# A change to a kernel

A Trainium2 kernel in Tile for eight cores. Each change is traced through the code before it is run; then its result is given, and at the end why.

## The inputs

From the reference program:

~~~python
kernel_name = 'mk_adaln_d1_jaxref_r8_700f6c'
~~~

The reference program's inputs, by name, type and shape, before any split over the cores:

~~~text
L0_attn_hidden_states: bfloat16 [4, 1024, 128]
L0_attn_Wqkv: bfloat16 [384, 128]
L0_attn_bqkv: bfloat16 [384]
L0_attn_Wd: bfloat16 [128, 128]
L0_attn_bd: bfloat16 [128]
L0_ffn_Wq: bfloat16 [512, 128]
L0_ffn_keys: bfloat16 [4, 128, 2, 64]
L0_ffn_down_embed: bfloat16 [2048, 128]
L0_ffn_up_embed: bfloat16 [2048, 128]
L0_ffn_Wg: bfloat16 [512, 128]
L0_ffn_Wu: bfloat16 [512, 128]
L0_ffn_Wd: bfloat16 [128, 512]
L0_c: bfloat16 [4, 128]
L0_wmod: bfloat16 [128, 768]
~~~

## The kernel

This version passes the check below. Parts that the changes do not touch are left out, as marked.

~~~python
import math
import numpy as np
import ml_dtypes
import concourse.bass as bass
import concourse.tile as tile
from concourse import mybir
from concourse.kernels.custom_comms.mesh import tile_mesh_allgather_device, tile_mesh_alltoall_device
BF = mybir.dt.bfloat16
F32 = mybir.dt.float32
U32 = mybir.dt.uint32
Alu = mybir.AluOpType
Act = mybir.ActivationFunctionType
AX = mybir.AxisListType
GRP = [list(range(8))]
NF = 15
def input_shard_spec():
    return {}
def _consts():
    cols = {}
    parts = []
    pos = 0
    def put(name, arr):
        nonlocal pos
        a = np.zeros((128, arr.shape[1]), np.float32)
        a[: arr.shape[0]] = arr
        cols[name] = (pos, arr.shape[1])
        parts.append(a)
        pos += arr.shape[1]
# ... lines 29 to 32 left out
    put("iota", np.tile(np.arange(128, dtype=np.float32)[None], (128, 1)))
# ... lines 34 to 39 left out
    for hh in range(4):
# ... lines 41 to 46 left out
    put("neg", np.tile(np.where(np.arange(32)[None] < loc[:, None], 0.0, -1e30), (1, 8)))
    put("cmask", np.where(np.arange(128)[None] > np.arange(128)[:, None], -1e30, 0.0))
    t = np.arange(1024, dtype=np.float32)
    C, S = np.cos(t), np.sin(t)
    Tq = np.zeros((128, 1024))
    Tk = np.zeros((128, 1024))
    sc = 8.0 ** -0.5
    for hh in range(4):
# ... lines 55 to 72 left out
    cb = np.concatenate(parts, 1)
# ... lines 74 to 87 left out
def kernel(tc, ins, outs):
# ... lines 89 to 91 left out
    cb_np, CC, arr_np = _consts()
    NCB = cb_np.shape[1]
    cbd = nc.inline_tensor(cb_np, name="cbtab")
# ... lines 95 to 99 left out
    clk = {"T": 0.0, "V": 0.0, "A": 0.0, "G": 0.0, "-": 0.0}
    def cost(e, op, a, k):
# ... lines 102 to 107 left out
        if e == "T":
            q = a[1].shape[0] <= 32
            return max(0.012, n / 4800) if q else max(0.025, n / 1200)
        if e == "A":
            return 0.06 + n / 1200
        if e == "G":
            return 0.1 + n / 500
        return 0.06 + n / (1700 if n > 600 else 960)
    class Px:
        def __init__(self, eng, e):
            self.eng, self.e = eng, e
        def __getattr__(self, op):
            f, e = getattr(self.eng, op), self.e
            def call(*a, **k):
                if cur[0] is None:
                    return f(*a, **k)
                cur[0].pend.append((e, cost(e, op, a, k), lambda: f(*a, **k)))
            return call
    V, A, G_, T_ = Px(nc.vector, "V"), Px(nc.scalar, "A"), Px(nc.gpsimd, "G"), Px(nc.tensor, "T")
    def defer(fn, wait=0.0):
        if cur[0] is None:
            fn()
        else:
            cur[0].pend.append(("-", wait, fn))
    def mm(o, l, r, start=True, stop=True, **k):
        return T_.matmul(o, l, r, start=start, stop=stop, skip_group_check=True, **k)
    sp_cm = tc.sbuf_pool(name="main", bufs=1)
    sp = sp_cm.__enter__()
    cb = sp.tile([128, NCB], BF, name="cb")
    arr = sp.tile([128, 576], BF, name="arr")
    wqkv = sp.tile([128, 3, 128], BF, name="wqkv")
    bqkv = sp.tile([128, 3], BF, name="bqkv")
    wmod = sp.tile([128, 768], BF, name="wmod")
    call = sp.tile([4, 128], BF, name="call")
    cown = sp.tile([128, 1], BF, name="cown")
    xres = sp.tile([128, 4, 128], BF, name="xres")
    wd_n = sp.tile([128, 128], BF, name="wd_n")
    bd = sp.tile([1, 128], BF, name="bd")
    rla = tc.sbuf_pool(name="rolla", bufs=2)
    ra = rla.__enter__()
    rl = tc.sbuf_pool(name="roll", bufs=2)
    rp = rl.__enter__()
    x_sb = rp.tile([128, 8, 128], BF, name="x_sb", tag="SW")
    xn = rp.tile([128, 8, 128], BF, name="xn", tag="SW")
    down_n = rp.tile([128, 16, 128], BF, name="down_n", tag="Q", bufs=1)
    stg = rp.tile([128, 32, 128], BF, name="stg", tag="Y", bufs=1)
    wq_n, keys_n, wg_n, wu_n, wdf_n = (stg[:, 4 * k : 4 * k + 4, :] for k in range(5))
    up_n = sp.tile([128, 16, 128], BF, name="up_n")
    def C(name, rows=128, a=0, n=None):
        p, w = CC[name]
        return cb[0:rows, p + a : p + a + (w if n is None else n)]
    c0 = CC["Tq"][0]
# ... lines 160 to 166 left out
    nc.scalar.dma_start(out=cb[:, c0:NCB], in_=cbd[:, c0:NCB])
# ... lines 168 to 181 left out
    ident = C("ident")
    iota = C("iota")
    hT = sp.tile([128, 1024], BF, name="hT")
    QF = [sp.tile([128, 1024], BF, name=f"QF{g}") for g in range(2)]
    KF = [sp.tile([128, 1024], BF, name=f"KF{g}") for g in range(2)]
    AV = [sp.tile([128, 64], BF, name=f"AV{i}") for i in range(8)]
    Ep = sp.tile([128, 4, 8, 2, 32], BF, name="Ep")
    dInit = sp.tile([128, 8, 72], BF, name="dInit")
    ones = sp.tile([128, 1], BF, name="ones")
    nc.vector.memset(ones[:], 1.0)
    ones1 = sp.tile([1, 128], BF, name="ones1")
    nc.vector.memset(ones1[:], 1.0)
    nhalf = sp.tile([128, 8], F32, name="nhalf")
    nc.gpsimd.memset(nhalf[:], -0.5)
    send = [sp.tile([64, 8, 32], BF, name=f"send{t}") for t in range(4)]
    recv = [sp.tile([64, 8, 32], BF, name=f"recv{t}") for t in range(4)]
    modv = sp.tile([128, 2], F32, name="modv")
    MOD = sp.tile([128, 512], F32, name="MOD")
    wdT = sp.tile([64, 2, 128], BF, name="wdT")
    BIAS = sp.tile([128, 128], F32, name="BIAS")
    fl3 = lambda t: t.rearrange("p a b -> p (a b)")
    def silu_small(dst, src, shape, tagn):
        th = sp.tile(shape, F32, name="th" + tagn)
        A.activation(th[:], src, Act.Tanh, scale=0.5)
        V.tensor_scalar(th[:], th[:], 1.0, 0.5, Alu.add, Alu.mult)
        V.tensor_tensor(dst, th[:], src, Alu.mult)
    pcm = tc.psum_pool(name="ps", bufs=1)
    pp = pcm.__enter__()
    state = {"lanes": False, "mutex": set()}
    free = ["w"]
    flags = set()
    def S4(nm="S"):
        return pp.tile([128, 4, 512], F32, name=nm, tag="S")
    def TF(nm="TF", shape=(128, 8, 64), dt=F32):
        return pp.tile(list(shape), dt, name=nm, tag="TF")
    def TU(nm="TU", shape=(128, 8, 32), dt=F32):
        return pp.tile(list(shape), dt, name=nm, tag="TU")
    def RAt(nm="RA", shape=(128, 128), dt=F32):
        return pp.tile(list(shape), dt, name=nm, tag="RA")
    def Wt(nm="w", shape=(128, 512), dt=F32, tag=None):
        if tag is None:
            tag = "w"
            if state["lanes"]:
                tag = free.pop(0)
                state["pb"] = tag
        return pp.tile(list(shape), dt, name=nm, tag=tag)
    def rel(b):
        defer(lambda: free.append(b))
    def relp():
        if "pb" in state:
            rel(state.pop("pb"))
    scown = sp.tile([128, 1], BF, name="scown")
    st = sp.tile([128, 8, 6], F32, name="st")
    mv = sp.tile([128, 8, 2], F32, name="mv")
    rstd = sp.tile([128, 8], F32, name="rstd")
    WA = sp.tile([128, 576], BF, name="WA")
    BA = sp.tile([128, 4], F32, name="BA")
    prod = sp.tile([128, 2, 512], BF, name="prod")
    dE = sp.tile([128, 8, 8], F32, name="dE")
    Vs = sp.tile([128, 64, 8], F32, name="Vs")
    gate = {}
    sqs = []
    def stats(c):
        ns = range(c * 4, c * 4 + 4)
        for n in ns:
            nc.vector.bn_stats(st[:, n, :], x_sb[:, n, :])
        for n in ns:
            nc.vector.bn_aggr(mv[:, n, :], st[:, n, :])
        r = slice(c * 4, c * 4 + 4)
        nc.vector.tensor_scalar(rstd[:, r], mv[:, r, 1], 1e-5, None, Alu.add)
        gate["pool"] = nc.gpsimd.tensor_tensor(rstd[:, r], rstd[:, r], nhalf[:, r], Alu.pow)
# ... lines 253 to 271 left out
    def lnorm(c):
        tp = (TF, TU)[c]("tp", (128, 512), BF)
        for n in range(c * 4, c * 4 + 4):
            gate["dve"] = nc.vector.tensor_scalar(xn[:, n, :], x_sb[:, n, :], mv[:, n, 0:1], rstd[:, n : n + 1], Alu.subtract, Alu.mult)
            gate["pe"] = nc.tensor.transpose(tp[:, (n % 4) * 128 : (n % 4) * 128 + 128], xn[:, n, :], ident)
        gate["act"] = nc.scalar.activation(hT[:, c * 512 : c * 512 + 512], tp[:], Act.Identity, bias=modv[:, 0:1], scale=modv[:, 1:2])
    def feats(c):
        cs = slice(c * 512, c * 512 + 512)
        fps = S4("fp") if c == 0 else None
        alt = (TF, TU, RAt, Wt)
        sq4 = rp.tile([128, 4, 512], BF, name="sq4", tag=("XB", "SW")[c], bufs=1 + c)
        for g in range(2):
            for a, (F, T) in enumerate(((QF, "Tq"), (KF, "Tk"))):
                o = a * 2 + g
                fp = fps[:, o, :] if c == 0 else alt[o]("fp", (128, 512))[:]
                mm(fp, WA[:, o * 128 : o * 128 + 128], hT[:, cs])
                if a == 0:
                    nc.vector.scalar_tensor_tensor(F[g][:, cs], fp, BA[:, o : o + 1], C(T)[:, cs], Alu.add, Alu.mult)
                else:
                    fa = rp.tile([128, 512], BF, name="fa", bufs=3)
                    nc.scalar.activation(fa[:], fp, Act.Identity, bias=BA[:, o : o + 1])
                    nc.vector.tensor_tensor(F[g][:, cs], fa[:], C(T)[:, cs], Alu.mult)
                k = a * 2 + g
                sq = sq4[:, k, :]
                if a == 0:
                    nc.scalar.activation(sq, F[g][:, cs], Act.Square)
                else:
                    nc.vector.tensor_tensor(sq, F[g][:, cs], F[g][:, cs], Alu.mult)
                sqs.append((k, c, sq))
    def diagv(c):
        while not free:
            yield 1
        bk = free.pop(0)
        vp = Wt("vp", (128, 4, 64), tag=bk)
        for n in range(4):
            mm(vp[:, n, :], hT[:, (c * 4 + n) * 128 : (c * 4 + n) * 128 + 128], WA[:, 512:576], start=(n == 0))
        A.copy(fl3(Vs[:, c * 32 : c * 32 + 32, :]), fl3(vp[:]))
        rel(bk)
        yield 1
        while not free:
            yield 1
        bk = free.pop(0)
        dg = Wt("dg", (128, 32), tag=bk)
        for g in range(2):
            cs = slice(c * 512, c * 512 + 512)
            V.tensor_tensor(prod[:, g, :], QF[g][:, cs], KF[g][:, cs], Alu.mult)
            for i in range(4):
                k = i * 128
                mm(dg[:, i * 8 + g : i * 8 + 8 : 2], prod[:, g, k : k + 128], C("bones"), start=(g == 0 and i == 0))
        r = slice(c * 4, c * 4 + 4)
        A.activation(fl3(dE[:, r, :]), dg[:], Act.Exp)
        rel(bk)
        V.tensor_tensor(
            dInit[:, r, 0:64].rearrange("p i (h c) -> p i h c", c=8),
            Vs[:, c * 32 : c * 32 + 32, :].rearrange("p (i h) c -> p i h c", i=4),
            dE[:, r, :].unsqueeze(3).to_broadcast([128, 4, 8, 8]),
            Alu.mult,
        )
        defer(lambda: dvd.add(c))
        yield 1
    def guard():
        nm = sp.tile([128, 2], F32, name="nm")
        np_ = S4("np")
        for k, c, sq in sqs:
            mm(np_[32 * k : 32 * k + 32, c, :], C("nq" if k < 2 else "nk"), sq)
        for c in range(2):
            nc.vector.tensor_reduce(nm[:, c : c + 1], np_[:, c, :], axis=AX.X, op=Alu.max)
        nmb = sp.tile([128, 1], BF, name="nmb")
        nc.vector.tensor_tensor(nmb[:], nm[:, 0:1], nm[:, 1:2], Alu.max)
        row = RAt("nrow")
        mm(row[0:1, :], nmb[:], ident)
        rs = sp.tile([1, 128], F32, name="nrs")
        nc.vector.tensor_copy(rs[:], row[0:1, :])
        pr = sp.tile([1, 64], F32, name="npr")
        nc.vector.tensor_tensor(pr[:], rs[:, 0:64], rs[:, 64:128], Alu.mult)
        pm1 = sp.tile([1, 1], F32, name="npm")
        nc.vector.reduce_max(pm1[:], pr[:], axis=AX.X)
        fl = sp.tile([1, 1], mybir.dt.int32, name="nfl")
        nc.vector.tensor_scalar(fl[:], pm1[:], 1000000.0, None, Alu.min)
        rv = nc.values_load(fl[0:1, 0:1], engines=[mybir.EngineType.PE, mybir.EngineType.DVE], min_val=0, max_val=1000000)
        with tc.If(rv > 5625):
            mt = [rp.tile([128, 128], BF, name=f"mt{g}", tag="SW") for g in range(2)]
            for g in range(2):
                nc.vector.memset(mt[g][:], 0.0)
            t2 = rp.tile([128, 128], F32, name="gt", tag="XB", bufs=1)
            m2 = sp.tile([128, 2], F32, name="m2")
            for i in range(8):
                qs = slice(i * 128, i * 128 + 128)
                for g in range(2):
                    for hh in range(4):
                        r = slice(32 * hh, 32 * hh + NF)
                        s_ = S4("sg")
                        sv = s_[:, 0:2, :].rearrange("p a b -> p (a b)")
                        n = (i + 1) * 128
                        for a in range(0, n, 512):
                            w = min(512, n - a)
                            mm(sv[:, a : a + w], QF[g][r, qs], KF[g][r, a : a + w])
                        nc.vector.tensor_tensor(t2[:], sv[:, n - 128 : n], C("cmask"), Alu.add)
                        nc.vector.reduce_max(m2[:, 0:1], t2[:], axis=AX.X)
                        if i:
                            nc.vector.reduce_max(m2[:, 1:2], sv[:, 0 : n - 128], axis=AX.X)
                            nc.vector.tensor_tensor(m2[:, 0:1], m2[:, 0:1], m2[:, 1:2], Alu.max)
                        nc.vector.tensor_scalar(mt[g][:, 32 * hh + 14 : 32 * hh + 15], m2[:, 0:1], -1.0, None, Alu.mult)
                    mp = RAt("mp")
                    mm(mp[:], mt[g][:], ident)
                    nc.vector.tensor_tensor(QF[g][:, qs], QF[g][:, qs], mp[:], Alu.add)
    def packed(c):
        ep = S4("ep")
        for hh in range(4):
            mm(ep[:, hh, 0:256], ident, C("neg"))
        for i in range(4):
            for g in range(2):
                for hh in range(4):
                    r = slice(32 * hh, 32 * hh + NF)
                    for s in range(4):
                        sl = slice((c * 4 + i) * 128 + 32 * s, (c * 4 + i) * 128 + 32 * s + 32)
                        o = (i * 2 + g) * 32
                        mm(ep[32 * s : 32 * s + 32, hh, o : o + 32], QF[g][r, sl], KF[g][r, sl], start=False)
        yield 1
        for hp in range(2):
            A.activation(
                Ep[:, hp * 2 : hp * 2 + 2, c * 4 : c * 4 + 4].rearrange("p h b c d -> p h (b c d)"), ep[:, hp * 2 : hp * 2 + 2, 0:256], Act.Exp
            )
        yield 1
        for hp in range(2):
            V.reduce_sum(
                dZ[:, hp * 2 : hp * 2 + 2, c * 4 : c * 4 + 4, :].rearrange("p h i g -> p h (i g)"),
                Ep[:, hp * 2 : hp * 2 + 2, c * 4 : c * 4 + 4].rearrange("p h i g d -> p h (i g) d"),
                axis=AX.X,
            )
        yield 1
        ready.add(c)
    ETs, TPs, done, ready, dvd = {}, {}, set(), set(), set()
    dZ = sp.tile([128, 4, 8, 2], F32, name="dZ")
    def scores(i):
        while i >= 4 and not (("c", i - 4) in flags and ("t", i - 4) in flags):
            yield 1
        ETs[i] = ET = ra.tile([128, i + 1, 8, 128], BF, name=f"ET{i}", tag=f"ET{i % 4}", bufs=1)
        qs = slice(i * 128, i * 128 + 128)
        for j0 in range(0, i + 1, 4):
            nj = min(4, i + 1 - j0)
            for g in range(2):
                s4 = S4("s_")
                for jj in range(nj):
                    for hh in range(4):
                        r = slice(32 * hh, 32 * hh + NF)
                        js = slice((j0 + jj) * 128, (j0 + jj) * 128 + 128)
                        mm(s4[:, hh, jj * 128 : jj * 128 + 128], KF[g][r, js], QF[g][r, qs], start=(jj == 0))
                yield 1
                for hh in range(4):
                    A.activation(
                        ET[:, j0 : j0 + nj, hh * 2 + g, :], s4[:, hh, 0 : nj * 128].rearrange("p (j q) -> p j q", q=128), Act.Exp
                    )
                    if hh == 1 and nj > 2:
                        yield 1
                yield 1
        done.add(i)
    def tphase(i):
        while i not in done or i // 4 not in ready or i // 4 not in dvd:
            yield 1
        ET = ETs[i]
        PT = (TF, TU)[i % 2]
# ... lines 434 to 437 left out
        Z = PT("Z", (128, 8))
# ... lines 439 to 448 left out
        Zi = ra.tile([128, 8], F32, name="Zi", bufs=4)
        V.reciprocal(Zi[:], Z[:])
        F = ra.tile([128, 8, 32], BF, name="F0")
        FT = ra.tile([128, 8, 32], BF, name="FT0")
# ... lines 453 to 460 left out
        FTT = ra.tile([128, 8, 64], BF, name="FTT1")
# ... lines 462 to 464 left out
        for k in range(1, 6):
# ... lines 466 to 479 left out
            if k == 5:
                TT = ra.tile([128, 8, 32], BF, name="T5", bufs=4)
                V.tensor_tensor(TT[:], pa[:, :, 32:64], FTT[:, :, 32:64], Alu.add)
                break
            new = ra.tile([128, 8, 64], BF, name=f"FTT{k + 1}") if k > 1 else FTT
            nxt = ra.tile([128, 8, 32], BF, name=f"F{k}")
# ... lines 486 to 499 left out
        TPs[i] = TT, Zi
        flags.add(("t", i))
    def chain(i):
        while i not in TPs:
            yield 1
        ET, (TT, Zi) = ETs[i], TPs[i]
        RA = RAt("RA", (128, 256))
        mm(RA[:, 0:64], ident, dInit[:, i, 0:64])
        for j in range(i):
            for h in range(8):
                mm(RA[:, h * 8 : h * 8 + 8], ET[:, j, h, :], AV[j][:, h * 8 : h * 8 + 8], start=False)
        for s in range(4):
            r = slice(32 * s, 32 * s + 32)
            if s:
                for h in range(8):
                    mm(RA[r, h * 8 : h * 8 + 8], ET[0 : 32 * s, i, h, 32 * s : 32 * s + 32], AV[i][0 : 32 * s, h * 8 : h * 8 + 8], start=False)
            R = ra.tile([128, 64], BF, name="R")
            V.tensor_tensor(
                R[r, :].rearrange("p (h c) -> p h c", c=8),
                RA[r, 0:64].rearrange("p (h c) -> p h c", c=8),
                Zi[r, :].unsqueeze(2).to_broadcast([32, 8, 8]),
                Alu.mult,
            )
            yield 1
            for h in range(8):
                mm(RA[r, 64 + h * 8 : 72 + h * 8], TT[r, h, :], R[r, h * 8 : h * 8 + 8], start=(h == 0))
            V.tensor_copy(AV[i][r, :], RA[r, 64:128])
            yield 1
        mm(RA[0:64, 128:256], AV[i][:], ident)
        V.tensor_copy(fl3(send[i // 2][:, (i % 2) * 4 : (i % 2) * 4 + 4, :]), RA[0:64, 128:256])
        if i % 2 == 1:
            defer(lambda: tile_mesh_alltoall_device(tc, recv[i // 2][:], send[i // 2][:], replica_groups=GRP))
            yield 1
            lanes.append(Lane([ffn(i // 2)], clk["V"] + 5.0, 0.3 + 0.1 * (i // 2)))
        yield 1
        flags.add(("c", i))
    def run(g):
        for _ in g:
            pass
    keysT = sp.tile([128, 4, 128], BF, name="keysT")
    downT = sp.tile([128, 16, 128], BF, name="downT")
    wgT = sp.tile([128, 4, 128], BF, name="wgT")
    wuT = sp.tile([128, 4, 128], BF, name="wuT")
    wdfT = sp.tile([128, 4, 128], BF, name="wdfT")
    wdfull = sp.tile([128, 128], BF, name="wdfull")
    Wc = sp.tile([128, 1024], BF, name="Wc")
    bvb = sp.tile([128, 128], BF, name="bvb")
    xb = sp.tile([128, 4, 128], F32, name="xb")
    gaT, sbT, cbT, gbT = (MOD[:, k * 128 : k * 128 + 128] for k in range(4))
    def prep():
        while not free:
            yield 1
        sc4 = sp.tile([4, 128], F32, name="sc4")
        silu_small(sc4[:], call[:], [4, 128], "b")
        sc3 = sp.tile([4, 3, 128], BF, name="sc3")
        scr = sp.tile([4, 128], F32, name="scr")
# ... lines 556 to 563 left out
        scT = sp.tile([128, 3, 4], BF, name="scT")
# ... lines 565 to 569 left out
        mods = sp.tile([4, 768], F32, name="mods")
        for c, (lo, hi) in enumerate(((0, 512), (512, 768))):
            m4 = Wt("m4")
            for n in range(3):
                mm(m4[0:4, 0 : hi - lo], scT[:, n, :], wmod[:, lo:hi], start=(n == 0), stop=(n == 2))
            A.copy(mods[:, lo:hi], m4[0:4, 0 : hi - lo])
            relp()
# ... lines 577 to 579 left out
        mexp = sp.tile([4, 512], F32, name="mexp")
        mabs = sp.tile([4, 128], F32, name="mabs")
        sgn = sp.tile([4, 128], F32, name="sgn")
        for src, dst in ((256, 0), (640, 384)):
# ... lines 584 to 594 left out
        oneB = sp.tile([4, 128], F32, name="oneB")
        G_.tensor_copy(oneB[:], C("oneB", 4))
        me = Wt("me")
        mm(me[:], oneB[:], mexp[:])
        A.copy(MOD[:], me[:])
        relp()
# ... lines 601 to 603 left out
        def tgrp(dst, srcs):
            t1 = Wt("t1", (128, 1024), BF)
            for n, sr in enumerate(srcs):
                T_.transpose(t1[:, n * 128 : n * 128 + 128], sr, ident)
            A.copy(dst, t1[:, 0 : len(srcs) * 128])
        for a in range(4):
            tgrp(fl3(downT[:, a * 4 : a * 4 + 4, :]), [down_n[:, a * 4 + n, :] for n in range(4)])
            relp()
            yield 1
# ... lines 613 to 634 left out
        t1 = Wt("t1", (128, 1024), BF)
        T_.transpose(t1[:, 0:128], wd_n[:], ident)
        T_.transpose(t1[0:64, 128:256], wd_n[:, 0:64], ident)
        T_.transpose(t1[0:64, 256:384], wd_n[:, 64:128], ident)
        A.copy(wdfull[:], t1[:, 0:128])
        A.copy(fl3(wdT[:]), t1[0:64, 128:384])
# ... lines 641 to 644 left out
        for p in range(2):
            wcp = Wt("wcp")
            for h in range(4):
                r = slice(64 * p, 64 * p + 64)
                mm(wcp[:, h * 128 : h * 128 + 128], wq_n[r, h, :], keysT[r, h, :], start=(h == 0))
            A.copy(Wc[:, p * 512 : p * 512 + 512], wcp[:])
            relp()
# ... lines 652 to 665 left out
    with tc.issue_after(gate["pool"].ins):
        iotaY = sp.tile([128, 128, 32], BF, name="iotaY")
        G_.tensor_copy(iotaY[:], iota.unsqueeze(2).to_broadcast([128, 128, 32]))
    def ffn(t):
        W = Wt
        while "prep" not in flags or (t > 1 and ("f", t - 2) not in flags):
            yield 1
        tanh = t < 3
        xo = rp.tile([128, 128], F32, name="xo", bufs=3)
        rc = rp.tile([64, 2, 128], BF, name="rc")
# ... lines 676 to 687 left out
        st2 = rp.tile([128, 6], F32, name="st2")
        mv2 = rp.tile([128, 2], F32, name="mv2")
        rs2 = rp.tile([128, 1], F32, name="rs2")
# ... lines 691 to 695 left out
        hn = rp.tile([128, 128], F32, name="hn")
# ... lines 697 to 699 left out
        hb = rp.tile([128, 128], BF, name="hb")
# ... lines 701 to 708 left out
        h2 = rp.tile([128, 128], BF, name="h2")
# ... lines 710 to 712 left out
        vx = rp.tile([128, 8, 8], F32, name="vx")
        vi = rp.tile([128, 8, 8], U32, name="vi")
        vf = rp.tile([128, 8, 8], F32, name="vf")
        cand = rp.tile([128, 4, 8, 8], F32, name="cand", bufs=1)
        top = rp.tile([128, 4, 8], F32, name="top")
        pk = rp.tile([128, 4, 8], U32, name="pk")
        SW = rp.tile([128, 16, 128], BF, name="SW")
        sgt = rp.tile([128, 512], BF, name="sgt")
# ... lines 721 to 723 left out
        am = rp.tile([128, 4, 128], BF, name="am")
        for p in range(2):
# ... lines 726 to 731 left out
            sims = rp.tile([128, 512], F32, name="sims", bufs=1)
# ... lines 733 to 747 left out
        def gate_up():
            while "C" in state["mutex"]:
                yield 1
            state["mutex"].add("C")
            for a in range(4):
                while not free:
                    yield 1
                bk = free.pop(0)
                w_ = W("w_", tag=bk)
                for n in range(4):
                    mm(w_[:, n * 128 : n * 128 + 128], downT[:, a * 4 + n, :], h2[:], start=(n == 0))
                yield 1
                swv = SW[:, a * 4 : a * 4 + 4, :]
                wv = w_[:].rearrange("p (b t) -> p b t", t=128)
                if tanh:
                    th = rp.tile([128, 4, 128], F32, name="th", bufs=1)
                    th1 = rp.tile([128, 4, 128], BF, name="th1")
                    wc_ = rp.tile([128, 4, 128], BF, name="wc_")
                    A.activation(fl3(th[:]), w_[:], Act.Tanh, scale=0.5)
                    A.copy(fl3(wc_[:]), w_[:])
                    rel(bk)
                    G_.tensor_scalar(th1[:], th[:], 1.0, None, Alu.add)
                    G_.tensor_tensor(swv, th1[:], wc_[:], Alu.mult)
                else:
                    A.activation(swv, wv, Act.Silu)
                    rel(bk)
                yield 1
            while not free:
                yield 1
            bk = free.pop(0)
            mg = W("mg", tag=bk)
            for n in range(4):
                mm(mg[:, n * 128 : n * 128 + 128], wgT[:, n, :], h2[:], start=(n == 0))
            yield 1
            if tanh:
                th = rp.tile([128, 4, 128], F32, name="th", bufs=1)
                th1 = rp.tile([128, 4, 128], BF, name="th1")
                wc_ = rp.tile([128, 4, 128], BF, name="wc_")
                A.activation(fl3(th[:]), mg[:], Act.Tanh, scale=0.5)
                A.copy(fl3(wc_[:]), mg[:])
                rel(bk)
                G_.tensor_scalar(fl3(th1[:]), fl3(th[:]), 1.0, None, Alu.add)
                G_.tensor_tensor(sgt[:], fl3(th1[:]), fl3(wc_[:]), Alu.mult)
            else:
                A.activation(sgt[:], mg[:], Act.Silu)
                rel(bk)
            yield 1
            while not free:
                yield 1
            bk = free.pop(0)
            mu = W("mu", tag=bk)
            for n in range(4):
                mm(mu[:, n * 128 : n * 128 + 128], wuT[:, n, :], h2[:], start=(n == 0))
            yield 1
            V.scalar_tensor_tensor(fl3(am[:]), sgt[:], 0.5 if tanh else 1.0, mu[:], Alu.mult, Alu.mult)
            rel(bk)
            yield 1
            state["mutex"].discard("C")
            fin.add("g")
        def topk():
            while "B" in state["mutex"]:
                yield 1
            state["mutex"].add("B")
            G_.tensor_copy(vf[:], vi[:])
            V.tensor_tensor(
                cand[:], vx[:, 0:4, :].unsqueeze(3).to_broadcast([128, 4, 8, 8]), vx[:, 4:8, :].unsqueeze(2).to_broadcast([128, 4, 8, 8]), Alu.add
            )
            yield 1
            for h in range(4):
                V.max(top[:, h, :], cand[:, h].rearrange("p a b -> p (a b)"))
            yield 1
            for h in range(4):
                V.max_index(pk[:, h, :], top[:, h, :], cand[:, h].rearrange("p a b -> p (a b)"))
            yield 1
            ij = rp.tile([128, 2, 32], U32, name="ij")
            pkf = pk[:].rearrange("p a b -> p (a b)")
            V.tensor_scalar(ij[:, 0], pkf, 3, None, Alu.logical_shift_right)
            V.tensor_scalar(ij[:, 1], pkf, 7, None, Alu.bitwise_and)
            ijf = rp.tile([128, 2, 32], BF, name="ijf")
            G_.tensor_copy(ijf[:], ij[:])
            pe = rp.tile([128, 4, 8], F32, name="pe")
            V.tensor_tensor(pe[:], top[:], top[:, :, 0:1].to_broadcast([128, 4, 8]), Alu.subtract)
            A.activation(pe[:], pe[:], Act.Exp)
            yield 1
            oh = rp.tile([128, 64, 8], F32, name="oh", bufs=1)
            V.tensor_tensor(
                oh[:], fl3(ijf[:]).unsqueeze(2).to_broadcast([128, 64, 8]), iota[:, 0:8].unsqueeze(1).to_broadcast([128, 64, 8]), Alu.is_equal
            )
            G_.tensor_tensor(
                oh[:].rearrange("p (a k) i -> p a k i", a=8),
                oh[:].rearrange("p (a k) i -> p a k i", a=8),
                vf[:].unsqueeze(2).to_broadcast([128, 8, 8, 8]),
                Alu.mult,
            )
            yield 1
            ps = rp.tile([128, 4], F32, name="psm")
            V.reduce_sum(ps[:], pe[:], axis=AX.X)
            V.reciprocal(ps[:], ps[:])
            if tanh:
                V.tensor_scalar(ps[:], ps[:], 0.5, None, Alu.mult)
            VV = rp.tile([128, 3, 4, 8], BF, name="VV")
            V.tensor_tensor(VV[:, 2], pe[:], ps[:].unsqueeze(2).to_broadcast([128, 4, 8]), Alu.mult)
            yield 2
            ixy = rp.tile([128, 2, 32], F32, name="ixy")
            V.reduce_sum(fl3(ixy[:]), oh[:], axis=AX.X)
            yield 1
            big = rp.tile([128, 32], F32, name="big")
            V.tensor_scalar(big[:], ixy[:, 0], 16.0, 127.0, Alu.is_ge, Alu.mult)
            vfl = VV[:].rearrange("p a b c -> p a (b c)")
            V.tensor_tensor(vfl[:, 1], big[:], ixy[:, 1], Alu.max)
            V.tensor_scalar(vfl[:, 0], ixy[:, 0], 15.0, None, Alu.min)
            yield 1
            state["mutex"].discard("B")
            res.append(vfl)
        res = []
        fin = set()
        me = cur[0]
        lanes.append(Lane([gate_up()], clk["T"], me.pen + 0.05))
        lanes.append(Lane([topk()], clk["V"], me.pen))
        while not res or "g" not in fin:
            yield 1
# ... lines 869 to 877 left out
        vts = rp.tile([128, 3, 32], BF, name="vts")
        V.tensor_copy(fl3(vts[:]), vt[:, 0:96])
        rel(bk)
        pm = rp.tile([128, 4, 32], BF, name="pm")
# ... lines 882 to 886 left out
        X = rp.tile([128, 16, 32], BF, name="X", bufs=1)
        V.tensor_tensor(X[:], iotaY[:, 0:16, :], vts[:, 0].unsqueeze(1).to_broadcast([128, 16, 32]), Alu.is_equal)
        yield 1
        XB = rp.tile([128, 4, 16, 32], BF, name="XB", bufs=1)
# ... lines 891 to 896 left out
        Y = rp.tile([128, 128, 32], BF, name="Y", bufs=1)
# ... lines 898 to 901 left out
        Q = rp.tile([128, 16, 128], BF, name="Q", bufs=1)
# ... lines 903 to 927 left out
        fo = rp.tile([128, 128], F32, name="fo")
        V.tensor_tensor(fo[:], o_[:, 0:128], gbT, Alu.mult)
        rel(bk)
        ob = rp.tile([128, 128], BF, name="ob")
        V.tensor_tensor(ob[:], fo[:], xo[:], Alu.add)
        every = rp.tile([128, 8, 128], BF, name="every")
# ... lines 934 to 940 left out
    class Lane:
        def __init__(self, gens, ready=0.0, pen=0.0):
            self.q, self.ready, self.pen, self.pend, self.blk = list(gens), ready, pen, [], False
        def head(self):
# ... lines 945 to 961 left out
        def issue(self):
            e, c, fn = self.pend.pop(0)
            t = max(self.ready, clk[e]) if e != "-" else self.ready
            fn()
            t += c
            while e == "T" and self.pend and self.pend[0][0] == "T" and c < 0.3:
                _, c2, fn = self.pend.pop(0)
                fn()
                c += c2
                t += c2
            if e != "-":
                clk[e] = t
            lag = 0.0 if e == "-" or (self.pend and self.pend[0][0] == e) else 0.18
            self.ready = t + lag
            state["last"] = t + lag
    lanes = []
    def tail():
        while ("c", 7) not in flags:
            yield 1
        free.extend(["TF", "TU", "RA"])
    def schedule():
        idle = 0
        while True:
            best = None
            for l in list(lanes):
                h = l.head()
                if h is None:
                    if not l.q:
                        lanes.remove(l)
                    continue
                if h[0] == "-":
                    l.issue()
                    best = None
                    break
                k = (max(l.ready, clk[h[0]]) + l.pen, l.pen)
                if best is None or k < best[0]:
                    best = (k, l)
            else:
                if best is not None:
                    idle = 0
                    best[1].issue()
                    continue
                idle += 1
                if not lanes:
                    return
                assert idle < 20, [l.q for l in lanes]
# ... lines 1008 to 1012 left out
    ENG = mybir.EngineType
    state["lanes"], state["last"] = True, 0.0
    with tc.manual_schedule(engines={ENG.PE, ENG.DVE, ENG.Activation}):
        lanes.append(Lane([chain(i) for i in range(8)], 0.0, 0.0))
        lanes.append(Lane([tphase(i) for i in range(0, 8, 2)], 0.0, 0.1))
        lanes.append(Lane([tphase(i) for i in range(1, 8, 2)], 0.0, 0.12))
        lanes.append(Lane([packed(0), scores(0), scores(1), packed(1)] + [scores(i) for i in range(2, 8)], 0.0, 0.2))
        lanes.append(Lane([diagv(0), diagv(1)], 0.0, 0.15))
        lanes.append(Lane([prep()], 6.0, 0.6))
        lanes.append(Lane([tail()]))
        schedule()
    for cm in (pcm, rl, rla, sp_cm):
        cm.__exit__(None, None, None)
~~~

## The check

Each version is built for the chip and then run in the instruction-level simulator with its race detector on. The run must end, and the outputs must be finite and agree with the reference within bounds. A version can fail by a data race, a semaphore race, a deadlock, NaN or inf, wrong values, a read of memory that it has not written, or a refusal by the build. The simulator fills memory that was never written with NaN and refuses most reads of bytes that still belong to an earlier tile. Tile gives a tile its slot at its first write; tiles of one tag take their slots in the order in which the code first writes them, while other ready work may be reordered; a deadlock over slots is found when the kernel is built.

## Change 1, to the kernel above

~~~diff
--- before.py
+++ after.py
@@ -107,7 +107,7 @@
             n *= d
         if e == "T":
             q = a[1].shape[0] <= 32
-            return max(0.012, n / 4800) if q else max(0.025, n / 1200)
+            return (max(0.012, n / 4800) if n < 128 else n / 2400) if q else max(0.025, n / 1200)
         if e == "A":
             return 0.06 + n / 1200
         if e == "G":
@@ -133,7 +133,8 @@
         return T_.matmul(o, l, r, start=start, stop=stop, skip_group_check=True, **k)
     sp_cm = tc.sbuf_pool(name="main", bufs=1)
     sp = sp_cm.__enter__()
-    cb = sp.tile([128, NCB], BF, name="cb")
+    NC0 = CC["Tq"][0]
+    cb = sp.tile([128, NC0], BF, name="cb")
     arr = sp.tile([128, 576], BF, name="arr")
     wqkv = sp.tile([128, 3, 128], BF, name="wqkv")
     bqkv = sp.tile([128, 3], BF, name="bqkv")
@@ -147,8 +148,8 @@
     ra = rla.__enter__()
     rl = tc.sbuf_pool(name="roll", bufs=2)
     rp = rl.__enter__()
-    x_sb = rp.tile([128, 8, 128], BF, name="x_sb", tag="SW")
-    xn = rp.tile([128, 8, 128], BF, name="xn", tag="SW")
+    x_sb, xn = (rp.tile([128, 8, 128], BF, name=n, tag="SW", bufs=3) for n in ("x_sb", "xn"))
+    tab = rp.tile([128, 2048], BF, name="tab", tag="SW", bufs=3)
     down_n = rp.tile([128, 16, 128], BF, name="down_n", tag="Q", bufs=1)
     stg = rp.tile([128, 32, 128], BF, name="stg", tag="Y", bufs=1)
     wq_n, keys_n, wg_n, wu_n, wdf_n = (stg[:, 4 * k : 4 * k + 4, :] for k in range(5))
@@ -164,7 +165,7 @@
     nc.sync.dma_start(out=cown[:], in_=ins["L0_c"][bass.ds(bidx, 1), :].rearrange("o p -> p o"))
     nc.scalar.dma_start(out=wmod[:], in_=ins["L0_wmod"][:, :])
     nc.sync.dma_start(out=bqkv[:], in_=ins["L0_attn_bqkv"].rearrange("(s p) -> p s", p=128))
-    nc.scalar.dma_start(out=cb[:, c0:NCB], in_=cbd[:, c0:NCB])
+    nc.scalar.dma_start(out=tab[:], in_=cbd[:, c0:NCB])
     nc.sync.dma_start(out=call[:], in_=ins["L0_c"][:, :])
     nc.sync.dma_start(out=wd_n[:], in_=ins["L0_attn_Wd"][:, :])
     nc.sync.dma_start(out=bd[:], in_=ins["L0_attn_bd"].rearrange("(o d) -> o d", o=1))
@@ -210,8 +211,8 @@
     state = {"lanes": False, "mutex": set()}
     free = ["w"]
     flags = set()
-    def S4(nm="S"):
-        return pp.tile([128, 4, 512], F32, name=nm, tag="S")
+    def S2(nm, g):
+        return pp.tile([128, 2, 512], F32, name=nm, tag="SA" if g == 0 else "SB")
     def TF(nm="TF", shape=(128, 8, 64), dt=F32):
         return pp.tile(list(shape), dt, name=nm, tag="TF")
     def TU(nm="TU", shape=(128, 8, 32), dt=F32):
@@ -277,20 +278,20 @@
         gate["act"] = nc.scalar.activation(hT[:, c * 512 : c * 512 + 512], tp[:], Act.Identity, bias=modv[:, 0:1], scale=modv[:, 1:2])
     def feats(c):
         cs = slice(c * 512, c * 512 + 512)
-        fps = S4("fp") if c == 0 else None
+        fps = [S2("fp", 0), S2("fp", 1)] if c == 0 else None
         alt = (TF, TU, RAt, Wt)
-        sq4 = rp.tile([128, 4, 512], BF, name="sq4", tag=("XB", "SW")[c], bufs=1 + c)
+        sq4 = rp.tile([128, 4, 512], BF, name="sq4", tag=("XB", "SW")[c], bufs=(1, 3)[c])
         for g in range(2):
             for a, (F, T) in enumerate(((QF, "Tq"), (KF, "Tk"))):
                 o = a * 2 + g
-                fp = fps[:, o, :] if c == 0 else alt[o]("fp", (128, 512))[:]
+                fp = fps[a][:, g, :] if c == 0 else alt[o]("fp", (128, 512))[:]
                 mm(fp, WA[:, o * 128 : o * 128 + 128], hT[:, cs])
                 if a == 0:
-                    nc.vector.scalar_tensor_tensor(F[g][:, cs], fp, BA[:, o : o + 1], C(T)[:, cs], Alu.add, Alu.mult)
+                    nc.vector.scalar_tensor_tensor(F[g][:, cs], fp, BA[:, o : o + 1], tab[:, 1024 * a + c * 512 : 1024 * a + c * 512 + 512], Alu.add, Alu.mult)
                 else:
                     fa = rp.tile([128, 512], BF, name="fa", bufs=3)
                     nc.scalar.activation(fa[:], fp, Act.Identity, bias=BA[:, o : o + 1])
-                    nc.vector.tensor_tensor(F[g][:, cs], fa[:], C(T)[:, cs], Alu.mult)
+                    nc.vector.tensor_tensor(F[g][:, cs], fa[:], tab[:, 1024 * a + c * 512 : 1024 * a + c * 512 + 512], Alu.mult)
                 k = a * 2 + g
                 sq = sq4[:, k, :]
                 if a == 0:
@@ -331,7 +332,7 @@
         yield 1
     def guard():
         nm = sp.tile([128, 2], F32, name="nm")
-        np_ = S4("np")
+        np_ = S2("np", 0)
         for k, c, sq in sqs:
             mm(np_[32 * k : 32 * k + 32, c, :], C("nq" if k < 2 else "nk"), sq)
         for c in range(2):
@@ -350,7 +351,7 @@
         nc.vector.tensor_scalar(fl[:], pm1[:], 1000000.0, None, Alu.min)
         rv = nc.values_load(fl[0:1, 0:1], engines=[mybir.EngineType.PE, mybir.EngineType.DVE], min_val=0, max_val=1000000)
         with tc.If(rv > 5625):
-            mt = [rp.tile([128, 128], BF, name=f"mt{g}", tag="SW") for g in range(2)]
+            mt = [rp.tile([128, 128], BF, name=f"mt{g}", tag="SW", bufs=3) for g in range(2)]
             for g in range(2):
                 nc.vector.memset(mt[g][:], 0.0)
             t2 = rp.tile([128, 128], F32, name="gt", tag="XB", bufs=1)
@@ -360,8 +361,8 @@
                 for g in range(2):
                     for hh in range(4):
                         r = slice(32 * hh, 32 * hh + NF)
-                        s_ = S4("sg")
-                        sv = s_[:, 0:2, :].rearrange("p a b -> p (a b)")
+                        s_ = S2("sg", hh % 2)
+                        sv = s_[:].rearrange("p a b -> p (a b)")
                         n = (i + 1) * 128
                         for a in range(0, n, 512):
                             w = min(512, n - a)
@@ -375,59 +376,52 @@
                     mp = RAt("mp")
                     mm(mp[:], mt[g][:], ident)
                     nc.vector.tensor_tensor(QF[g][:, qs], QF[g][:, qs], mp[:], Alu.add)
-    def packed(c):
-        ep = S4("ep")
-        for hh in range(4):
-            mm(ep[:, hh, 0:256], ident, C("neg"))
+    def packed(c, p):
+        ep = S2("ep", p)
+        for b in range(2):
+            mm(ep[:, b, 0:256], ident, C("neg"))
         for i in range(4):
             for g in range(2):
-                for hh in range(4):
-                    r = slice(32 * hh, 32 * hh + NF)
+                for b in range(2):
+                    r = slice(32 * (2 * p + b), 32 * (2 * p + b) + NF)
                     for s in range(4):
                         sl = slice((c * 4 + i) * 128 + 32 * s, (c * 4 + i) * 128 + 32 * s + 32)
                         o = (i * 2 + g) * 32
-                        mm(ep[32 * s : 32 * s + 32, hh, o : o + 32], QF[g][r, sl], KF[g][r, sl], start=False)
-        yield 1
-        for hp in range(2):
-            A.activation(
-                Ep[:, hp * 2 : hp * 2 + 2, c * 4 : c * 4 + 4].rearrange("p h b c d -> p h (b c d)"), ep[:, hp * 2 : hp * 2 + 2, 0:256], Act.Exp
-            )
-        yield 1
-        for hp in range(2):
-            V.reduce_sum(
-                dZ[:, hp * 2 : hp * 2 + 2, c * 4 : c * 4 + 4, :].rearrange("p h i g -> p h (i g)"),
-                Ep[:, hp * 2 : hp * 2 + 2, c * 4 : c * 4 + 4].rearrange("p h i g d -> p h (i g) d"),
-                axis=AX.X,
-            )
-        yield 1
-        ready.add(c)
-    ETs, TPs, done, ready, dvd = {}, {}, set(), set(), set()
+                        mm(ep[32 * s : 32 * s + 32, b, o : o + 32], QF[g][r, sl], KF[g][r, sl], start=False)
+        v = Ep[:, 2 * p : 2 * p + 2, c * 4 : c * 4 + 4]
+        A.activation(v.rearrange("p h b c d -> p h (b c d)"), ep[:, :, 0:256], Act.Exp)
+        yield 1
+        V.reduce_sum(
+            dZ[:, 2 * p : 2 * p + 2, c * 4 : c * 4 + 4, :].rearrange("p h i g -> p h (i g)"), v.rearrange("p h i g d -> p h (i g) d"), axis=AX.X
+        )
+        yield 1
+        ready[c] = ready.get(c, 0) + 1
+    ETs, TPs, done, ready, dvd = {}, {}, {}, {}, set()
     dZ = sp.tile([128, 4, 8, 2], F32, name="dZ")
-    def scores(i):
+    def scores(i, p):
         while i >= 4 and not (("c", i - 4) in flags and ("t", i - 4) in flags):
             yield 1
-        ETs[i] = ET = ra.tile([128, i + 1, 8, 128], BF, name=f"ET{i}", tag=f"ET{i % 4}", bufs=1)
+        if i not in ETs:
+            ETs[i] = ra.tile([128, i + 1, 8, 128], BF, name=f"ET{i}", tag=f"ET{i % 4}", bufs=1)
+        ET = ETs[i]
         qs = slice(i * 128, i * 128 + 128)
         for j0 in range(0, i + 1, 4):
             nj = min(4, i + 1 - j0)
             for g in range(2):
-                s4 = S4("s_")
+                s2 = S2("s_", p)
                 for jj in range(nj):
-                    for hh in range(4):
-                        r = slice(32 * hh, 32 * hh + NF)
+                    for b in range(2):
+                        r = slice(32 * (2 * p + b), 32 * (2 * p + b) + NF)
                         js = slice((j0 + jj) * 128, (j0 + jj) * 128 + 128)
-                        mm(s4[:, hh, jj * 128 : jj * 128 + 128], KF[g][r, js], QF[g][r, qs], start=(jj == 0))
-                yield 1
-                for hh in range(4):
+                        mm(s2[:, b, jj * 128 : jj * 128 + 128], KF[g][r, js], QF[g][r, qs], start=(jj == 0))
+                for b in range(2):
                     A.activation(
-                        ET[:, j0 : j0 + nj, hh * 2 + g, :], s4[:, hh, 0 : nj * 128].rearrange("p (j q) -> p j q", q=128), Act.Exp
+                        ET[:, j0 : j0 + nj, (2 * p + b) * 2 + g, :], s2[:, b, 0 : nj * 128].rearrange("p (j q) -> p j q", q=128), Act.Exp
                     )
-                    if hh == 1 and nj > 2:
-                        yield 1
-                yield 1
-        done.add(i)
+                yield 1
+        done[i] = done.get(i, 0) + 1
     def tphase(i):
-        while i not in done or i // 4 not in ready or i // 4 not in dvd:
+        while done.get(i) != 2 or ready.get(i // 4) != 2 or i // 4 not in dvd:
             yield 1
         ET = ETs[i]
         PT = (TF, TU)[i % 2]
@@ -530,7 +524,7 @@
         if i % 2 == 1:
             defer(lambda: tile_mesh_alltoall_device(tc, recv[i // 2][:], send[i // 2][:], replica_groups=GRP))
             yield 1
-            lanes.append(Lane([ffn(i // 2)], clk["V"] + 5.0, 0.3 + 0.1 * (i // 2)))
+            lanes.append(Lane([ffn(i // 2)], clk["V"] + 5.0, 0.15 + 0.03 * (i // 2)))
         yield 1
         flags.add(("c", i))
     def run(g):
@@ -572,7 +566,7 @@
             m4 = Wt("m4")
             for n in range(3):
                 mm(m4[0:4, 0 : hi - lo], scT[:, n, :], wmod[:, lo:hi], start=(n == 0), stop=(n == 2))
-            A.copy(mods[:, lo:hi], m4[0:4, 0 : hi - lo])
+            V.tensor_copy(mods[:, lo:hi], m4[0:4, 0 : hi - lo])
             relp()
             yield 1
             while not free:
@@ -596,7 +590,7 @@
         G_.tensor_copy(oneB[:], C("oneB", 4))
         me = Wt("me")
         mm(me[:], oneB[:], mexp[:])
-        A.copy(MOD[:], me[:])
+        V.tensor_copy(MOD[:], me[:])
         relp()
         yield 1
         while not free:
@@ -605,7 +599,7 @@
             t1 = Wt("t1", (128, 1024), BF)
             for n, sr in enumerate(srcs):
                 T_.transpose(t1[:, n * 128 : n * 128 + 128], sr, ident)
-            A.copy(dst, t1[:, 0 : len(srcs) * 128])
+            V.tensor_copy(dst, t1[:, 0 : len(srcs) * 128])
         for a in range(4):
             tgrp(fl3(downT[:, a * 4 : a * 4 + 4, :]), [down_n[:, a * 4 + n, :] for n in range(4)])
             relp()
@@ -636,8 +630,8 @@
         T_.transpose(t1[:, 0:128], wd_n[:], ident)
         T_.transpose(t1[0:64, 128:256], wd_n[:, 0:64], ident)
         T_.transpose(t1[0:64, 256:384], wd_n[:, 64:128], ident)
-        A.copy(wdfull[:], t1[:, 0:128])
-        A.copy(fl3(wdT[:]), t1[0:64, 128:384])
+        V.tensor_copy(wdfull[:], t1[:, 0:128])
+        V.tensor_copy(fl3(wdT[:]), t1[0:64, 128:384])
         relp()
         yield 1
         while not free:
@@ -647,7 +641,7 @@
             for h in range(4):
                 r = slice(64 * p, 64 * p + 64)
                 mm(wcp[:, h * 128 : h * 128 + 128], wq_n[r, h, :], keysT[r, h, :], start=(h == 0))
-            A.copy(Wc[:, p * 512 : p * 512 + 512], wcp[:])
+            V.tensor_copy(Wc[:, p * 512 : p * 512 + 512], wcp[:])
             relp()
             yield 1
             while not free:
@@ -668,7 +662,7 @@
         G_.tensor_copy(iotaY[:], iota.unsqueeze(2).to_broadcast([128, 128, 32]))
     def ffn(t):
         W = Wt
-        while "prep" not in flags or (t > 1 and ("f", t - 2) not in flags):
+        while "prep" not in flags or (t > 1 and ("m", t - 2) not in flags) or (t > 2 and ("f", t - 3) not in flags):
             yield 1
         tanh = t < 3
         xo = rp.tile([128, 128], F32, name="xo", bufs=3)
@@ -716,12 +710,12 @@
         cand = rp.tile([128, 4, 8, 8], F32, name="cand", bufs=1)
         top = rp.tile([128, 4, 8], F32, name="top")
         pk = rp.tile([128, 4, 8], U32, name="pk")
-        SW = rp.tile([128, 16, 128], BF, name="SW")
+        SW = rp.tile([128, 16, 128], BF, name="SW", bufs=3)
         sgt = rp.tile([128, 512], BF, name="sgt")
         while "A" in state["mutex"]:
             yield 1
         state["mutex"].add("A")
-        am = rp.tile([128, 4, 128], BF, name="am")
+        am = rp.tile([128, 4, 128], BF, name="am", bufs=3)
         for p in range(2):
             while not free:
                 yield 1
@@ -760,14 +754,10 @@
                 swv = SW[:, a * 4 : a * 4 + 4, :]
                 wv = w_[:].rearrange("p (b t) -> p b t", t=128)
                 if tanh:
-                    th = rp.tile([128, 4, 128], F32, name="th", bufs=1)
-                    th1 = rp.tile([128, 4, 128], BF, name="th1")
-                    wc_ = rp.tile([128, 4, 128], BF, name="wc_")
+                    th = rp.tile([128, 4, 128], F32, name="th", bufs=2)
                     A.activation(fl3(th[:]), w_[:], Act.Tanh, scale=0.5)
-                    A.copy(fl3(wc_[:]), w_[:])
+                    V.scalar_tensor_tensor(swv, th[:], 1.0, wv, Alu.add, Alu.mult)
                     rel(bk)
-                    G_.tensor_scalar(th1[:], th[:], 1.0, None, Alu.add)
-                    G_.tensor_tensor(swv, th1[:], wc_[:], Alu.mult)
                 else:
                     A.activation(swv, wv, Act.Silu)
                     rel(bk)
@@ -780,14 +770,10 @@
                 mm(mg[:, n * 128 : n * 128 + 128], wgT[:, n, :], h2[:], start=(n == 0))
             yield 1
             if tanh:
-                th = rp.tile([128, 4, 128], F32, name="th", bufs=1)
-                th1 = rp.tile([128, 4, 128], BF, name="th1")
-                wc_ = rp.tile([128, 4, 128], BF, name="wc_")
+                th = rp.tile([128, 4, 128], F32, name="th", bufs=2)
                 A.activation(fl3(th[:]), mg[:], Act.Tanh, scale=0.5)
-                A.copy(fl3(wc_[:]), mg[:])
+                V.scalar_tensor_tensor(sgt[:], fl3(th[:]), 1.0, mg[:], Alu.add, Alu.mult)
                 rel(bk)
-                G_.tensor_scalar(fl3(th1[:]), fl3(th[:]), 1.0, None, Alu.add)
-                G_.tensor_tensor(sgt[:], fl3(th1[:]), fl3(wc_[:]), Alu.mult)
             else:
                 A.activation(sgt[:], mg[:], Act.Silu)
                 rel(bk)
@@ -862,9 +848,12 @@
         res = []
         fin = set()
         me = cur[0]
-        lanes.append(Lane([gate_up()], clk["T"], me.pen + 0.05))
+        lanes.append(Lane([gate_up()], clk["T"], me.pen + 0.02))
         lanes.append(Lane([topk()], clk["V"], me.pen))
         while not res or "g" not in fin:
+            yield 1
+        flags.add(("m", t))
+        while t > 1 and ("f", t - 2) not in flags:
             yield 1
         vfl = res[0]
         while not free:
@@ -993,7 +982,7 @@
                     l.issue()
                     best = None
                     break
-                k = (max(l.ready, clk[h[0]]) + l.pen, l.pen)
+                k = (max(l.ready, clk[h[0]]) + l.pen - 0.1 * max(0.0, clk[h[0]] - l.ready), l.pen)
                 if best is None or k < best[0]:
                     best = (k, l)
             else:
@@ -1014,11 +1003,14 @@
     state["lanes"], state["last"] = True, 0.0
     with tc.manual_schedule(engines={ENG.PE, ENG.DVE, ENG.Activation}):
         lanes.append(Lane([chain(i) for i in range(8)], 0.0, 0.0))
-        lanes.append(Lane([tphase(i) for i in range(0, 8, 2)], 0.0, 0.1))
-        lanes.append(Lane([tphase(i) for i in range(1, 8, 2)], 0.0, 0.12))
-        lanes.append(Lane([packed(0), scores(0), scores(1), packed(1)] + [scores(i) for i in range(2, 8)], 0.0, 0.2))
-        lanes.append(Lane([diagv(0), diagv(1)], 0.0, 0.15))
-        lanes.append(Lane([prep()], 6.0, 0.6))
+        lanes.append(Lane([tphase(i) for i in range(0, 8, 2)], 0.0, 0.05))
+        lanes.append(Lane([tphase(i) for i in range(1, 8, 2)], 0.0, 0.08))
+        for p in range(2):
+            lanes.append(
+                Lane([packed(0, p), scores(0, p), scores(1, p), packed(1, p)] + [scores(i, p) for i in range(2, 8)], 0.0, 0.1 + 0.01 * p)
+            )
+        lanes.append(Lane([diagv(0), diagv(1)], 0.0, 0.1))
+        lanes.append(Lane([prep()], 6.0, 0.15))
         lanes.append(Lane([tail()]))
         schedule()
     for cm in (pcm, rl, rla, sp_cm):
~~~

### Trace

1. The hunks, in order.
- `cost`: the T estimate for operands of at most 32 rows. It feeds only the issue-order model.
- `cb` shrinks to `[128, NC0]`. `x_sb`, `xn` and the new `tab` `[128, 2048]` take tag "SW" with 3 slots, and the second constant DMA goes to `tab`.
- `S4` (4 PSUM banks, tag "S") becomes `S2` (2 banks, tags "SA" and "SB").
- `feats`: reads `fps[a][:, g, :]` and slices of `tab`; `sq4` of c=1 sits on "SW" with 3 slots.
- `guard`: `np_` and `s_` use the new tags, and `mt` stays on "SW" with 3 slots.
- `packed` and `scores` split into halves p; `done` and `ready` become counters.
- `chain`: the penalty of the ffn lanes.
- `prep`: seven `A.copy` evacuations become `V.tensor_copy`.
- `ffn`: start gates, `SW` and `am` with 3 slots, `th` with 2, a fused `V.scalar_tensor_tensor` for three ops, flag "m", and a wait on `("f", t - 2)`.
- `schedule`: the key formula; the lane list and its penalties.

2. Constants. `NC0 = CC["Tq"][0]` equals `c0`. The DMA `out=tab[:], in_=cbd[:, c0:NCB]` needs NCB - c0 = 2048, that is Tq then Tk (1024 each) at the end of the table. The `put` lines for them are left out. The indices `1024 * a + c * 512` run 0, 512, 1024, 1536, each 512 wide, and the last ends at 2048. With Tq first, a=0 gets Tq and a=1 gets Tk. The printed `put("neg")` and `put("cmask")` precede the Tq computation, so they lie in the part kept in `cb`.

3. Does "SW" run short of slots? First writers: `x_sb`, `xn` and `tab` take three. `sq4` of c=1 comes fourth and needs a tile released; `x_sb` is last read in the printed code by `lnorm(1)`, which does not depend on that `sq4`. `mt0` and `mt1` then want two more; `xn` ends at the transposes, and `tab` ends at the last `F[g][:, cs]` multiply of `feats(1)`, which precedes the guard's values. The `bufs` values agree (`(1, 3)[c]` for c=1, and 3 at the others). The ffn's `SW` comes after all of those.

4. Space, bytes per partition: `cb` -4096, one more "SW" slot +4096, `am` +1024, `th` +2048, `th1` and `wc_` gone (two slots of 1024 each) -4096. The net is -1024. PSUM: SA 2 + SB 2 replace S 4; the total is unchanged.

5. `feats` and `guard`. For c=0, SA banks 0 and 1 hold a=0 (g=0, 1) and SB holds a=1; each matmul starts its own bank. `np_[32 * k : ..., c, :]` indexes c in 0..1 of a two-bank tile, one quadrant per k. In the guarded block `sv` is 1024 columns; n reaches 1024 in two pieces of 512, one bank each. `hh % 2` reuses SA at hh=2 after the readers of hh=0, tracked by the slot.

6. `packed(c, p)`. Bank b first receives `mm(ep[:, b, 0:256], ident, C("neg"))` with start, all four quadrants, columns 0..255. The `start=False` matmuls write o = 0, 32, ..., 224, so each adds where the bit is set, as the Trainium skill's PSUM page describes. First head for p=1, b=0: r = 64..78, goes into `Ep[:, 2]`; last p=1, b=1: r = 96..110, into `Ep[:, 3]`. All four heads of `Ep` and `dZ` are covered. Could two row tiles collide in one bank? Among the 15-row matmuls, bank b sees only row tile 2p+b, and p=0 and p=1 have different tiles and banks. The full-height `neg` matmul precedes them on the PE in program order and runs in another tiling mode (full height against 15 rows), while the collision on the PSUM page is between different row tiles of one tiling mode.

7. `scores(i, p)`. Trip i=0: nj=1, two g, two banks, columns 0..127. i=4: j0=0 with nj=4, then j0=4 with nj=1. i=7: j0=0 and 4, nj=4, 512 columns, one bank exactly. ET index `(2 * p + b) * 2 + g`: p=0 gives 0..3, p=1 gives 4..7; the same head layout as `hh * 2 + g`. Who allocates ET? Whichever lane arrives first; the other finds `i in ETs`. Both halves must be issued before `done[i]` is 2, because the increment follows a `yield 1`; `tphase` waits `done.get(i) != 2`, and `chain` waits for `TPs`. A half ET is therefore not read.

8. Can the lanes block each other? Lane p waits only on flags ("c", i-4) and ("t", i-4), which need `done[i-4] == 2`, reached by both lanes without i. `packed(1, p)` precedes `scores(2, p)`, so `ready[1]` becomes 2 before i=4 is needed. SA is used only by lane 0 and SB only by lane 1, in each lane's own order. No cycle appears.

9. `prep` on VectorE: each copy has one PSUM input and an SBUF output, legal for that engine; the bf16 `t1` is only read. `relp()` still follows the copy.

10. The fused op: `V.scalar_tensor_tensor(swv, th[:], 1.0, wv, Alu.add, Alu.mult)` gives (tanh + 1)·w, the product formerly made in three ops; the 0.5 factors remain in `ps` and `am`. One tensor input is PSUM and one SBUF, which the PSUM page permits. `rel(bk)` moved after the VectorE read, so the bank returns only after its last reader was issued. `th` has 2 slots inside mutex "C".

11. ffn overlap. t=2 starts after ("m", 0), t=3 after ("m", 1) and ("f", 0); thus at most three live. Tiles read after "m": `SW`, `am`, `xo` have 3 slots. `sgt`, `h2`, `vx`, `vi`, `vf` and `top`, as printed, are consumed by `gate_up` or `topk`, both finished at "m". `vts`, `pm`, X, XB, Y and Q come after the wait on ("f", t-2).

12. `VV` is the exception: default 2 slots, read after "m" through `vfl` (the reading lines are left out). Could `VV(2)` be written while `VV(0)` still awaits its reader? Tile would make that write wait for the release; a deadlock needs it issued on VectorE ahead of work the reader needs. After ("m", 0) lane 0 has no `f` wait (`t > 1` is false) and asks for a bank at once, standing earlier in `lanes` and carrying the lowest ffn penalty. ffn(2) must first load, normalise, transpose, pass mutex "A", compute sims, pass mutex "B", then reach `VV`. The same holds for t=3 against t=1. The margin is order, not a flag, so a residual risk remains.

13. Scheduler: the key keeps a finite ordering; engine order changes, while dependencies are still Tile's. Waiting generators still find a runnable lane in steps 8 and 11, so the `idle < 20` assertion is not evidently threatened; `head` is left out.

14. Forecast. No certain fault was found. The riskiest new access is the two-slot `VV` under three overlapping ffn lanes; `while t > 1 and ("f", t - 2) not in flags` sits after "m" and does not hold lanes 0 and 1 back, which closes it in practice. If that fails, a slot deadlock would come first. A pass is the likelier result.

Verdict before the run: it passes the check (chance of passing: 77 in 100).

### Result

The version passed the check.

## Why change 1 passed

A near version deadlocked:

~~~text
concourse.bass_interp.DeadlockException: Deadlock detected!
Tile xo_5439 (needed by I-5488, InstTensorTensor from kernel.py::124) is waiting for a slot of tag 'xo' (without tag= or offset=, a tile's tag is its name) of pool 'roll' (bufs=3); all of that tag's slots are held by xo_4158, xo_4161, xo_5265.
If the tiles on a line above must be live at the same time, raise bufs= for their tag or give some of them another tag.
Core 0, ins I-5489, InstTensorTensor from kernel.py::124 deadlocked waiting for instruction I-5488, InstTensorTensor from kernel.py::124 to start in instruction I-5489
[cut]
~~~

From that version to this one:

~~~diff
--- before.py
+++ after.py
@@ -663,5 +663,5 @@
     def ffn(t):
         W = Wt
-        while "prep" not in flags or (t > 1 and ("m", t - 2) not in flags):
+        while "prep" not in flags or (t > 1 and ("m", t - 2) not in flags) or (t > 2 and ("f", t - 3) not in flags):
             yield 1
         tanh = t < 3
~~~

The place most likely to break was the slots of `xo`: `xo = rp.tile([128, 128], F32, name="xo", bufs=3)`. The new start gate lets lane t begin at `("m", t - 2)`, before lane t-2 has finished, so lanes can overlap further than under the passing kernel's `("f", t - 2)`.

The near version had only the "m" clause. Lane 3 could then start once `("m", 1)` was set while lane 0 still held its `xo`, whose printed last reader is `V.tensor_tensor(ob[:], fo[:], xo[:], Alu.add)`. The message says that `xo_5439` waits for a slot of tag 'xo' (bufs=3) with all three held. Each ffn lane makes one `xo` and `chain` appends four such lanes, so the four tiles named are those of all four lanes, live at once over three slots; the waiting one is likely lane 3's. VectorE order is fixed under `manual_schedule`, so likely the blocked write I-5488 stands ahead of work that a holder's release needs; the message shows I-5489 waiting for I-5488.

The added clause `(t > 2 and ("f", t - 3) not in flags)` holds lane 3 until lane 0 is done, so at most three `xo` are live. The line that sets "f" is left out. The deciding rule, slots given at first write and held until release, is in the check's text and the message. The passing kernel was protected by `("f", t - 2)`: two lanes, three slots.

On a chip. No chip run of this version is shown, and a pass in the simulator leaves that open.

The trace in hindsight. The forecast was right. Step 11 decided it: "at most three live", with `xo` at 3 slots, which is the limit the near version broke. Step 14 ranked `VV` above `xo` as the riskiest access; the message names `xo`, but for the near version, which lacks the clause that bounds `xo` here.

One count is false. Step 1: "seven `A.copy` evacuations"; the diff changes six (`mods`, `MOD`, `dst`, `wdfull`, `wdT`, `Wc`).

The byte sum in step 4 holds: -4096 + 4096 + 1024 + 2048 - 4096 = -1024. The pass settles step 12's doubt on `VV` for the issue order that was built, and steps 2 and 13 likewise, which leaned on left-out `put` lines and `head`. Steps 11 and 12 also rest on left-out readers and on the unprinted setting of "f".

To carry over. When a start gate is loosened to an earlier flag under a fixed engine order, count for each tag how many lanes can hold a tile at once, and compare that with its `bufs` up to the tile's last reader.
